# Window attention: mask seeding of the score banks as four 64×64 tile matmuls, with a second, half-swapped copy of the mask constant

A Trainium2 kernel in raw Bass, reviewed for correctness before it was run.

## The reference

~~~python
import numpy as np
import jax
import jax.numpy as jnp
def _softmax(x, axis=-1):
    return jax.nn.softmax(x, axis=axis)
def _gelu(x):
    return jax.nn.gelu(x, approximate=True)
def _silu(x):
    return jax.nn.silu(x)
def _sigmoid(x):
    return jax.nn.sigmoid(x)
def _layernorm(x, axis=-1, eps=1e-05):
    m = jnp.mean(x, axis=axis, keepdims=True)
    v = jnp.var(x, axis=axis, keepdims=True)
    return (x - m) / jnp.sqrt(v + eps)
def _scatter_add(tgt, idx, src, axis=0):
    return tgt.at[idx].add(src)
def _segment_sum(src, seg, n):
    return jax.ops.segment_sum(src, seg, n)
kernel_name = 'mk_sandwich_d1_jaxref_r8_d1d55c'
def setup_inputs(seed: int=0):
    np.random.seed(seed)
    _w = jnp.asarray
    def _L0_attn_setup():
        import math
        import jax, jax.numpy as jnp
        import numpy as np
        D_MODEL = 128
        N_HEADS = 16
        D_K = D_MODEL // N_HEADS
        D_C = 32
        B, S = (2, 256)
        key = jax.random.key(seed)
        ks = jax.random.split(key, 7)
        sd = lambda fan_in: 1.0 / math.sqrt(fan_in)
        return {'x': jax.random.normal(ks[0], (B, S, D_MODEL), dtype=jnp.float32), 'W_dq': jax.random.uniform(ks[1], (D_MODEL, D_C), minval=-sd(D_MODEL), maxval=sd(D_MODEL), dtype=jnp.float32), 'W_uq': jax.random.uniform(ks[2], (D_C, N_HEADS * D_K), minval=-sd(D_C), maxval=sd(D_C), dtype=jnp.float32), 'W_dkv': jax.random.uniform(ks[3], (D_MODEL, D_C), minval=-sd(D_MODEL), maxval=sd(D_MODEL), dtype=jnp.float32), 'W_uk': jax.random.uniform(ks[4], (D_C, N_HEADS * D_K), minval=-sd(D_C), maxval=sd(D_C), dtype=jnp.float32), 'W_uv': jax.random.uniform(ks[5], (D_C, N_HEADS * D_K), minval=-sd(D_C), maxval=sd(D_C), dtype=jnp.float32), 'W_o': jax.random.uniform(ks[6], (N_HEADS * D_K, D_MODEL), minval=-sd(N_HEADS * D_K), maxval=sd(N_HEADS * D_K), dtype=jnp.float32)}
    _L0_attn_in = _L0_attn_setup()
    def _L0_ffn_setup():
        import jax, jax.numpy as jnp
        import numpy as np
        DIM = 128
        DEPTH = 2
        HEADS = 8
        DIM_HEAD = 64
        WINDOW = 64
        INNER = HEADS * DIM_HEAD
        HID = int(DIM * 4 * 2 / 3)
        B, N = (2, 1024)
        QK_SCALE = 8.0
        def shift_token(t):
            t1, t2 = jnp.split(t, 2, axis=-1)
            t2 = jnp.pad(t2, ((0, 0), (1, 0), (0, 0)))[:, :-1]
            return jnp.concatenate([t1, t2], axis=-1)
        def l2norm(t):
            return t / jnp.clip(jnp.linalg.norm(t, axis=-1, keepdims=True), 1e-12)
        def rotate_half(x):
            x1, x2 = jnp.split(x, 2, axis=-1)
            return jnp.concatenate([-x2, x1], axis=-1)
        def rotary_xpos(q, k):
            n = q.shape[-2]
            half_idx = jnp.arange(0, DIM_HEAD, 2, dtype=jnp.float32)
            inv_freq = 1.0 / 10000.0 ** (half_idx / DIM_HEAD)
            t = jnp.arange(n, dtype=jnp.float32)
            freqs = t[:, None] * inv_freq[None, :]
            freqs = jnp.concatenate([freqs, freqs], axis=-1)
            base = (half_idx + 0.4 * DIM_HEAD) / (1.4 * DIM_HEAD)
            power = (t - n // 2) / float(WINDOW // 2)
            scale = base[None, :] ** power[:, None]
            scale = jnp.concatenate([scale, scale], axis=-1)
            cos, sin = (jnp.cos(freqs), jnp.sin(freqs))
            q = q * cos * scale + rotate_half(q) * sin * scale
            k = k * cos / scale + rotate_half(k) * sin / scale
            return (q, k)
        def local_attention(q, k, v):
            b, h, n, d = q.shape
            w = n // WINDOW
            bq = q.reshape(b, h, w, WINDOW, d) * QK_SCALE
            bk = k.reshape(b, h, w, WINDOW, d)
            bv = v.reshape(b, h, w, WINDOW, d)
            def look_around(t):
                p = jnp.pad(t, ((0, 0), (0, 0), (1, 0), (0, 0), (0, 0)))
                return jnp.concatenate([p[:, :, :w], p[:, :, 1:]], axis=3)
            bk, bv = (look_around(bk), look_around(bv))
            bt = jnp.arange(n).reshape(w, WINDOW)
            btp = jnp.pad(bt, ((1, 0), (0, 0)), constant_values=-1)
            btk = jnp.concatenate([btp[:w], btp[1:]], axis=1)
            sim = jnp.einsum('bhwid,bhwjd->bhwij', bq, bk)
            i = bt[:, :, None]
            j = btk[:, None, :]
            mask = (i < j) | (i > j + WINDOW) | (j == -1)
            sim = jnp.where(mask, -jnp.finfo(sim.dtype).max, sim)
            attn = jax.nn.softmax(sim, axis=-1)
            out = jnp.einsum('bhwij,bhwjd->bhwid', attn, bv)
            return out.reshape(b, h, n, d)
        def _layer(x, wqkv, qs, ksc, wo, lg, lb, w1, b1, w2, b2):
            b, n, _ = x.shape
            h = shift_token(x)
            qkv = h @ wqkv
            q, k, v = jnp.split(qkv, 3, axis=-1)
            to_heads = lambda t: t.reshape(b, n, HEADS, DIM_HEAD).transpose(0, 2, 1, 3)
            q, k, v = (to_heads(q), to_heads(k), to_heads(v))
            q = l2norm(q) * qs
            k = l2norm(k) * ksc
            q, k = rotary_xpos(q, k)
            o = local_attention(q, k, v)
            o = o.transpose(0, 2, 1, 3).reshape(b, n, INNER)
            x = x + o @ wo
            h = shift_token(x)
            mu = h.mean(-1, keepdims=True)
            var = h.var(-1, keepdims=True)
            h = (h - mu) / jnp.sqrt(var + 1e-05) * lg + lb
            h = h @ w1 + b1
            a, g = jnp.split(h, 2, axis=-1)
            h = a * jax.nn.gelu(g, approximate=False)
            x = x + h @ w2 + b2
            return x
        key = jax.random.key(seed)
        ks = jax.random.split(key, 6)
        return {'x': jax.random.normal(ks[0], (B, N, DIM), jnp.float32), 'wqkv': jax.random.normal(ks[1], (DEPTH, DIM, 3 * INNER), jnp.float32) * 0.02, 'q_scale': jnp.ones((DEPTH, DIM_HEAD), jnp.float32), 'k_scale': jnp.ones((DEPTH, DIM_HEAD), jnp.float32), 'wo': jax.random.normal(ks[2], (DEPTH, INNER, DIM), jnp.float32) * 0.02, 'ln_g': jnp.ones((DEPTH, DIM), jnp.float32), 'ln_b': jnp.zeros((DEPTH, DIM), jnp.float32), 'w1': jax.random.normal(ks[3], (DEPTH, DIM, 2 * HID), jnp.float32) * 0.02, 'b1': jnp.zeros((DEPTH, 2 * HID), jnp.float32), 'w2': jax.random.normal(ks[4], (DEPTH, HID, DIM), jnp.float32) * 0.02, 'b2': jnp.zeros((DEPTH, DIM), jnp.float32)}
    _L0_ffn_in = _L0_ffn_setup()
    _d = {'L0_attn_x': _L0_attn_in['x'], 'L0_attn_W_dq': _L0_attn_in['W_dq'], 'L0_attn_W_uq': _L0_attn_in['W_uq'], 'L0_attn_W_dkv': _L0_attn_in['W_dkv'], 'L0_attn_W_uk': _L0_attn_in['W_uk'], 'L0_attn_W_uv': _L0_attn_in['W_uv'], 'L0_attn_W_o': _L0_attn_in['W_o'], 'L0_ffn_wqkv': _L0_ffn_in['wqkv'], 'L0_ffn_q_scale': _L0_ffn_in['q_scale'], 'L0_ffn_k_scale': _L0_ffn_in['k_scale'], 'L0_ffn_wo': _L0_ffn_in['wo'], 'L0_ffn_ln_g': _L0_ffn_in['ln_g'], 'L0_ffn_ln_b': _L0_ffn_in['ln_b'], 'L0_ffn_w1': _L0_ffn_in['w1'], 'L0_ffn_b1': _L0_ffn_in['b1'], 'L0_ffn_w2': _L0_ffn_in['w2'], 'L0_ffn_b2': _L0_ffn_in['b2']}
    _x0 = _d['L0_attn_x']
    _d['L0_attn_x'] = jax.random.normal(jax.random.fold_in(jax.random.key(seed), 1), (4, 1024, 128), dtype=_x0.dtype)
    del _x0
    return _d
def reference(L0_attn_x, L0_attn_W_dq, L0_attn_W_uq, L0_attn_W_dkv, L0_attn_W_uk, L0_attn_W_uv, L0_attn_W_o, L0_ffn_wqkv, L0_ffn_q_scale, L0_ffn_k_scale, L0_ffn_wo, L0_ffn_ln_g, L0_ffn_ln_b, L0_ffn_w1, L0_ffn_b1, L0_ffn_w2, L0_ffn_b2):
    def _L0_attn_ref(x, W_dq, W_uq, W_dkv, W_uk, W_uv, W_o):
        import math
        import jax, jax.numpy as jnp
        import numpy as np
        D_MODEL = 128
        N_HEADS = 16
        D_K = D_MODEL // N_HEADS
        D_C = 32
        B, S = (2, 256)
        Bx, Sx, _ = x.shape
        c_q = x @ W_dq
        Q = (c_q @ W_uq).reshape(Bx, Sx, N_HEADS, D_K)
        c_kv = x @ W_dkv
        K = (c_kv @ W_uk).reshape(Bx, Sx, N_HEADS, D_K)
        V = (c_kv @ W_uv).reshape(Bx, Sx, N_HEADS, D_K)
        scores = jnp.einsum('bqhd,bkhd->bhqk', Q, K) / math.sqrt(D_K)
        causal = jnp.tril(jnp.ones((Sx, Sx), dtype=bool))
        scores = jnp.where(causal, scores, -jnp.inf)
        attn = jax.nn.softmax(scores, axis=-1)
        out = jnp.einsum('bhqk,bkhd->bqhd', attn, V).reshape(Bx, Sx, N_HEADS * D_K)
        return out @ W_o
    def _L0_ffn_ref(x, wqkv, q_scale, k_scale, wo, ln_g, ln_b, w1, b1, w2, b2):
        import jax, jax.numpy as jnp
        import numpy as np
        DIM = 128
        DEPTH = 2
        HEADS = 8
        DIM_HEAD = 64
        WINDOW = 64
        INNER = HEADS * DIM_HEAD
        HID = int(DIM * 4 * 2 / 3)
        B, N = (2, 1024)
        QK_SCALE = 8.0
        def shift_token(t):
            t1, t2 = jnp.split(t, 2, axis=-1)
            t2 = jnp.pad(t2, ((0, 0), (1, 0), (0, 0)))[:, :-1]
            return jnp.concatenate([t1, t2], axis=-1)
        def l2norm(t):
            return t / jnp.clip(jnp.linalg.norm(t, axis=-1, keepdims=True), 1e-12)
        def rotate_half(x):
            x1, x2 = jnp.split(x, 2, axis=-1)
            return jnp.concatenate([-x2, x1], axis=-1)
        def rotary_xpos(q, k):
            n = q.shape[-2]
            half_idx = jnp.arange(0, DIM_HEAD, 2, dtype=jnp.float32)
            inv_freq = 1.0 / 10000.0 ** (half_idx / DIM_HEAD)
            t = jnp.arange(n, dtype=jnp.float32)
            freqs = t[:, None] * inv_freq[None, :]
            freqs = jnp.concatenate([freqs, freqs], axis=-1)
            base = (half_idx + 0.4 * DIM_HEAD) / (1.4 * DIM_HEAD)
            power = (t - n // 2) / float(WINDOW // 2)
            scale = base[None, :] ** power[:, None]
            scale = jnp.concatenate([scale, scale], axis=-1)
            cos, sin = (jnp.cos(freqs), jnp.sin(freqs))
            q = q * cos * scale + rotate_half(q) * sin * scale
            k = k * cos / scale + rotate_half(k) * sin / scale
            return (q, k)
        def local_attention(q, k, v):
            b, h, n, d = q.shape
            w = n // WINDOW
            bq = q.reshape(b, h, w, WINDOW, d) * QK_SCALE
            bk = k.reshape(b, h, w, WINDOW, d)
            bv = v.reshape(b, h, w, WINDOW, d)
            def look_around(t):
                p = jnp.pad(t, ((0, 0), (0, 0), (1, 0), (0, 0), (0, 0)))
                return jnp.concatenate([p[:, :, :w], p[:, :, 1:]], axis=3)
            bk, bv = (look_around(bk), look_around(bv))
            bt = jnp.arange(n).reshape(w, WINDOW)
            btp = jnp.pad(bt, ((1, 0), (0, 0)), constant_values=-1)
            btk = jnp.concatenate([btp[:w], btp[1:]], axis=1)
            sim = jnp.einsum('bhwid,bhwjd->bhwij', bq, bk)
            i = bt[:, :, None]
            j = btk[:, None, :]
            mask = (i < j) | (i > j + WINDOW) | (j == -1)
            sim = jnp.where(mask, -jnp.finfo(sim.dtype).max, sim)
            attn = jax.nn.softmax(sim, axis=-1)
            out = jnp.einsum('bhwij,bhwjd->bhwid', attn, bv)
            return out.reshape(b, h, n, d)
        def _layer(x, wqkv, qs, ksc, wo, lg, lb, w1, b1, w2, b2):
            b, n, _ = x.shape
            h = shift_token(x)
            qkv = h @ wqkv
            q, k, v = jnp.split(qkv, 3, axis=-1)
            to_heads = lambda t: t.reshape(b, n, HEADS, DIM_HEAD).transpose(0, 2, 1, 3)
            q, k, v = (to_heads(q), to_heads(k), to_heads(v))
            q = l2norm(q) * qs
            k = l2norm(k) * ksc
            q, k = rotary_xpos(q, k)
            o = local_attention(q, k, v)
            o = o.transpose(0, 2, 1, 3).reshape(b, n, INNER)
            x = x + o @ wo
            h = shift_token(x)
            mu = h.mean(-1, keepdims=True)
            var = h.var(-1, keepdims=True)
            h = (h - mu) / jnp.sqrt(var + 1e-05) * lg + lb
            h = h @ w1 + b1
            a, g = jnp.split(h, 2, axis=-1)
            h = a * jax.nn.gelu(g, approximate=False)
            x = x + h @ w2 + b2
            return x
        for l in range(DEPTH):
            x = _layer(x, wqkv[l], q_scale[l], k_scale[l], wo[l], ln_g[l], ln_b[l], w1[l], b1[l], w2[l], b2[l])
        return x
    x = L0_attn_x
    x = x + _layernorm(_L0_attn_ref(_layernorm(x, axis=-1), L0_attn_W_dq, L0_attn_W_uq, L0_attn_W_dkv, L0_attn_W_uk, L0_attn_W_uv, L0_attn_W_o), axis=-1)
    x = x + _layernorm(_L0_ffn_ref(_layernorm(x, axis=-1), L0_ffn_wqkv, L0_ffn_q_scale, L0_ffn_k_scale, L0_ffn_wo, L0_ffn_ln_g, L0_ffn_ln_b, L0_ffn_w1, L0_ffn_b1, L0_ffn_w2, L0_ffn_b2), axis=-1)
    return x
_drawn_inputs = setup_inputs
def setup_inputs(seed=0):
    import zlib
    import numpy as np
    out = dict(_drawn_inputs(seed))
    spreads = {'L0_ffn_q_scale': (1.0, 0.6),
     'L0_ffn_k_scale': (1.0, 0.6),
     'L0_ffn_ln_g': (1.0, 0.6),
     'L0_ffn_ln_b': (0.0, 0.8),
     'L0_ffn_b1': (0.0, 0.8),
     'L0_ffn_b2': (0.0, 0.8)}
    factors = {'L0_ffn_w1': 7.511, 'L0_ffn_w2': 7.395}
    for name, (base, spread) in spreads.items():
        noise = np.random.default_rng([zlib.crc32(name.encode()), seed]).standard_normal(out[name].shape)
        drawn = base * np.exp(spread * noise) if base else spread * noise
        out[name] = jnp.asarray(drawn.astype(out[name].dtype))
    for name, factor in factors.items():
        out[name] = (out[name] * factor).astype(out[name].dtype)
    return out
~~~

## The kernel before

This version passed the check below.

Parts that the change does not touch are left out, as marked.

~~~python
from contextlib import ExitStack
import numpy as np
import concourse.bass as bass
from concourse import mybir
F32 = mybir.dt.float32
BF16 = mybir.dt.bfloat16
ALU = mybir.AluOpType
ACT = mybir.ActivationFunctionType
AX = mybir.AxisListType
B, S, D = 4, 1024, 128
P = 128
NT = B * S // P
TB = S // P
NCH = NT // 4
NH, DK, DC = 16, 8, 32
HG = 4
NG = NH // HG
NPAIR = 9
PARTS = 4
ROWS = NPAIR * DK
NM = 3 * HG
KROWS = ROWS + NM
VA = DK + 1
VPAD = 32 - VA
SCALE0 = float(1.0 / np.sqrt(np.float32(DK)))
NEG = -1e30
EPS = 1e-5
DEPTH, HEADS, DH, WIN = 2, 8, 64, 64
INNER = HEADS * DH
QK_SCALE = 8.0
KEYS = 3 * WIN
HID = int(D * 4 * 2 / 3)
HC = 114
HCS = [HC, HC, HID - 2 * HC]
# ... lines 35 to 40 left out
def load_group(sp, io, sb, b, g):
    into = sb["stack_in"][g]
    q_src = io["q_parts"][b, g].rearrange("a d j n -> (a d) (j n)").unsqueeze(1).broadcast_to((3 * DK, 3, HG * S))
    k_src = io["k_parts"][b, g].rearrange("d r j n -> (d r) (j n)").unsqueeze(0).broadcast_to((3, 3 * DK, HG * S))
    sp.dma_start(sb["qs"][0:ROWS, g, :, :], q_src).then_inc(into, 16)
    sp.dma_start(sb["ks"][0:ROWS, g, :, :], k_src).then_inc(into, 16)
def send_parts(sp, io, sb, c):
    pair, place, cols, parts_out = c // 2, c % PARTS, slice(512 * (c % 2), 512 * (c % 2) + 512), sb["parts_out"]
# ... lines 49 to 53 left out
def project(nc, io, sb):
    with ExitStack() as ctx:
        def tile(name, shape, dt=F32):
            return ctx.enter_context(nc.sbuf_tensor(name, shape, dt))
        def sem(name):
            return ctx.enter_context(nc.semaphore(name))
# ... lines 60 to 70 left out
        psT = ctx.enter_context(nc.psum_tensor("p_psT", [P, 2, 512], F32))
        psC = ctx.enter_context(nc.psum_tensor("p_psC", [P, 512], F32))
        psQK = ctx.enter_context(nc.psum_tensor("p_psQK", [P, 2, 512], F32))
        psV = ctx.enter_context(nc.psum_tensor("p_psV", [P, 512], F32))
# ... lines 75 to 198 left out
        def _(pe):
# ... lines 200 to 202 left out
            pe.matmul(psQK[:, 0, 0:D], w_downT[0:DC, :], sb["w_uq"][0:DC, :], start=True, stop=True)
            pe.matmul(psQK[:, 1, 0:2 * D], w_downT[DC:2 * DC, :], sb["w_ukv"][DC:2 * DC, :], start=True, stop=True).then_inc(w_done, 1)
            def transposes(c, par):
                at_least(pe, xn_done, 0, c, 1)
# ... lines 207 to 210 left out
            def heads(c, par):
# ... lines 212 to 214 left out
                for w in range(2):
                    if not isinstance(c, int) or c > 0:
                        pe.wait_ge(rem1_done, 2 * c + w - 1)
                    pe.matmul(psQK[:, w, :], w_heads[:, w, :], xnT[:, par, :], start=True, stop=True).then_inc(qk_done, 1)
                if not isinstance(c, int) or c > 0:
                    pe.wait_ge(v_copied, c)
# ... lines 221 to 224 left out
MAX_UNITS = [(i, j, kc) for i in range(TB) for j in range(HG) for kc in range(i // 4 + 1)]
EXP_GROUPS = [(qc, kt) for qc in range(2) for kt in range(4 * qc + 4)]
NMU, NGR = len(MAX_UNITS), len(EXP_GROUPS)
NM_A = sum(1 for i, _, _ in MAX_UNITS if i < 4)
NSTAGE = B * NG
AV_LAG = 2
LEAD, FAST, SKEW = 32, 8, 24
def max_until(G):
    return max(0, min(NSTAGE * NMU, LEAD + min(FAST * (G + 1), SKEW + HG * (G + 1))))
def max_group(u):
    G = -1
# ... lines 236 to 252 left out
def nm_slot(s, half):
    G = nm_turn_group(s, half)
    before = sum(1 for s2 in range(NSTAGE) for h2 in range(2) if nm_turn_group(s2, h2) < G)
    return slots_until(G + 1) + before
def max_slot(u):
    G = max_group(u)
    return u + sum(1 for e in range(NSTAGE) for qc in range(2) if o_turn_group(e, qc) < G)
def o_slot(e, qc):
    G = o_turn_group(e, qc)
# ... lines 262 to 264 left out
def attend(nc, io, sb):
    with ExitStack() as ctx:
        def tile(name, shape, dt=F32):
            return ctx.enter_context(nc.sbuf_tensor(name, shape, dt))
        def sem(name):
            return ctx.enter_context(nc.semaphore(name))
        NPROB, NRING, MRING = 5, 3, 4
# ... lines 272 to 279 left out
        psM = ctx.enter_context(nc.psum_tensor("a_psM", [P, MRING, 512], F32))
        psE = ctx.enter_context(nc.psum_tensor("a_psE", [P, NRING, 512], F32))
        psO = ctx.enter_context(nc.psum_tensor("a_psO", [P, 512], F32))
# ... lines 283 to 289 left out
        GROUPS = range(NSTAGE * NGR)
        @block.sync
        def _(sp):
            def send_maxima(s, half):
                sp.wait_ge(e_read, nm_slot(s, half) + 1)
                cols = slice(512 * half, 512 * half + 512)
                sp.dma_start(qs[ROWS:KROWS, s % NG, :, cols], nmT[:, s % 2, cols].unsqueeze(1).broadcast_to((NM, HG, 512))).then_inc(nm_in[half], 16)
            load_group(sp, io, sb, 0, 1)
            send_parts(sp, io, sb, 5)
# ... lines 299 to 317 left out
        def _(pe):
            def max_unit(u):
# ... lines 320 to 326 left out
                pe.matmul(out, qs[0:ROWS, g, j, i * P:(i + 1) * P], ks[0:ROWS, g, j, 512 * kc:512 * kc + n],
                          start=True, stop=True).then_inc(m_ready, 1)
            def score(G, j):
                e, (qc, kt) = G // NGR, EXP_GROUPS[G % NGR]
# ... lines 331 to 338 left out
                mm = pe.matmul(psE[:, r % NRING, j % share * w:(j % share + 1) * w], ks[0:KROWS, g, j, kt * P:(kt + 1) * P], qs[0:KROWS, g, j, q0:q0 + w],
                               start=True, stop=True)
                if j % share == share - 1:
                    mm.then_inc(e_ready, 1)
            def values(G):
# ... lines 344 to 348 left out
                if kt == 0:
                    ge(pe, o_copied, 2 * e + qc)
                col = ((e % NG) * NT + (e // NG) * TB + kt) * HG * VA
                for j in range(HG):
                    mm = pe.matmul(psO[32 * j:32 * j + 32, q0:512], v_flat[:, col + j * VA:col + j * VA + 32],
                                   prob[G % NPROB][:, j, 0:512 - q0], start=(kt == 0), stop=(kt == 4 * qc + 3),
                                   skip_group_check=True)
                mm.then_inc(av_done, 1)
            def turn_maxima(s, half):
# ... lines 358 to 360 left out
                for t in range(4):
                    i = 4 * half + t
                    mm = pe.transpose(psEb[0:NM, r % NRING, t * P:(t + 1) * P], nmp[:, s % 2, i, :, :].rearrange("p j a -> p (j a)"), sb["ident_b"])
                mm.then_inc(e_ready, 1)
            def turn_outputs(e, qc):
# ... lines 366 to 434 left out
        def _(pool):
            def mask(G):
                p = prob[G % NPROB][:, :, 0:P]
                pool.wait_ge(e_read, exp_slot(G, HG - 1) + 1)
                pool.affine_select(p, p, [[0, HG], [1, P]], ALU.is_ge, 0.0, base=0, channel_multiplier=-1).then_inc(masked, 1)
            def cut_maxima(s, half):
                step = (2 * s + half) * 3
                tiles = slice(4 * half, 4 * half + 4)
                whole = nm[:, s % 2, 0, tiles, :].rearrange("p i j -> p (i j)")
                part = [nmp[:, s % 2, tiles, :, a].rearrange("p i j -> p (i j)") for a in range(3)]
# ... lines 445 to 459 left out
            for G in GROUPS:
                e, n = G // NGR, G % NGR
                qc, kt = EXP_GROUPS[n]
                if kt >= 4 * qc:
                    mask(G)
                if n == 2 and e + 1 < NSTAGE:
                    cut_maxima(e + 1, 0)
# ... lines 467 to 469 left out
        def _(dve):
            dve.wait_ge(sb["const_in"], 64)
            def maximum(u):
# ... lines 473 to 479 left out
                if kc == i // 4:
                    dve.tensor_tensor_reduce(scores, scores, sb["mask_q"][:, 512 - n:512], -1.0, -3.0 * NEG, ALU.add, ALU.min, low).then_inc(m_read, 1)
                else:
                    dve.tensor_reduce(low, scores, AX.X, ALU.max, negate=True).then_inc(m_read, 1)
            def merge(s):
                dve.wait_ge(m_read, max_slot(s * NMU + NMU - 1) + 1)
                low = nm[:, s % 2, 0, 4:TB, :]
                dve.tensor_tensor(low, low, nm[:, s % 2, 1, 4:TB, :], ALU.min).then_inc(nm_merged, 1)
            def outputs(e, qc):
                r = o_slot(e, qc)
# ... lines 490 to 493 left out
                dve.wait_ge(rec_done, 2 * e + qc + 1)
                out = sb["o_tok"][:, b * TB + 4 * qc:b * TB + 4 * qc + 4, g * HG * DK:(g + 1) * HG * DK].rearrange("p t (j d) -> p t j d", d=DK)
                dve.tensor_tensor(out, ps[:, :, :, 0:DK], rec[:, qc, :, :].unsqueeze(3).broadcast_to((P, 4, HG, DK)), ALU.mult).then_inc(m_read, 1)
            for G in range(-1, NSTAGE * NGR):
                for u in range(max_until(G - 1) if G >= 0 else 0, max_until(G)):
# ... lines 499 to 506 left out
def pipelined(eng, n, ring, steps):
# ... lines 508 to 512 left out
    for s in range(n + deepest):
        slot(s, s % ring, False)
def at_least(eng, sem, base, t, k):
    if isinstance(t, int) and t + k <= 0:
        return
    eng.wait_ge(sem, base + t + k)
WINDOW_LOADS = 16 * (4 + 4 * DEPTH)
def load_window_weights(sp, io, sb):
    loads = [(sb["cos"], io["c_cos"]), (sb["sin"], io["c_sin"]), (sb["mask_w"], io["c_mask_w"]), (sb["carry"], io["c_carry"])]
    for l in range(DEPTH):
        loads += [(sb["wqkv"][:, l * 3 * INNER:(l + 1) * 3 * INNER], io["wqkv"][l]),
                  (sb["wo"][:, l * 4 * D:(l + 1) * 4 * D].rearrange("p (c n) -> p c n", n=D), io["wo"][l].rearrange("(c p) n -> p c n", p=P))]
        loads += [(sb["scales"][:, l, w, :], io[name][l:l + 1, :].broadcast_to((P, DH))) for w, name in ((0, "q_scale"), (1, "k_scale"))]
    for dst, src in loads:
        sp.dma_start(dst, src).then_inc(sb["w_in"], 16)
def load_mlp_weights(nc, sp, io, sb, layer):
# ... lines 529 to 534 left out
    with nc.allow_non_contiguous_dma("a bias to a partition each"):
        for w in range(2):
            for c in range(3):
                sp.dma_start(b1[0:HCS[c], w, c:c + 1], b1_l[w, c * HC:c * HC + HCS[c]].unsqueeze(1)).then_inc(w_in, 16)
        sp.dma_start(sb["lg"], io["ln_g"][layer].unsqueeze(1)).then_inc(w_in, 16)
        sp.dma_start(sb["lb"], io["ln_b"][layer].unsqueeze(1)).then_inc(w_in, 16)
    sp.dma_start(sb["b2"], io["b2"][bass.ds(layer, 1), :].broadcast_to((P, D))).then_inc(w_in, 16)
    sp.dma_start(sb["shift"], io["c_shift"]).then_inc(w_in, 16)
    sp.dma_start(sb["carry_m"], io["c_carry_m"]).then_inc(w_in, 16)
def mix(nc, io, sb):
    with ExitStack() as ctx:
        def tile(name, shape, dt=F32):
            return ctx.enter_context(nc.sbuf_tensor(name, shape, dt))
        def sem(name):
            return ctx.enter_context(nc.semaphore("m_" + name))
# ... lines 550 to 556 left out
        psT = ctx.enter_context(nc.psum_tensor("m_psT", [P, 2, 512], F32))
        psA = ctx.enter_context(nc.psum_tensor("m_psA", [P, 4, 512], F32))
# ... lines 559 to 571 left out
        def _(pe):
# ... lines 573 to 579 left out
            def project_out(c, r):
                at_least(pe, oT_copied, 0, c, 1)
                at_least(pe, an_done, 0, c, -3)
                for t in range(4):
                    i = pe.matmul(psA[:, r, t * P:(t + 1) * P], ocT[:, r % 2, t, :], sb["w_o"], start=True, stop=True)
                i.then_inc(a_done, 1)
            pipelined(pe, NCH, 4, [(1, turn), (1, project_out)])
# ... lines 587 to 645 left out
def window(nc, io, sb, layer):
    base = layer * NT
    with ExitStack() as ctx:
        def tile(name, shape, dt=F32):
            return ctx.enter_context(nc.sbuf_tensor(f"{name}{layer}", shape, dt))
        def sem(name):
            return sb["kept"]("w_" + name)
        wqkv, wo = sb["wqkv"], sb["wo"]
        cos, sin = tile("w_cos", [P, TB, 2, DH]), tile("w_sin", [P, TB, 2, DH])
        hT = tile("w_hT", [P, 2, P + 1])
        sq = tile("w_sq", [P, 2 * INNER])
# ... lines 657 to 659 left out
        rot = tile("w_rot", [P, 2, 2 * INNER])
        qT, kT = tile("w_qT", [P, 2, 4, P]), tile("w_kT", [P, 2, 4, WIN + S])
        v = [tile(f"w_v{r}_", [P, INNER]) for r in range(4)]
        vb = [tile(f"w_vb{r}_", [P, INNER]) for r in range(4)]
# ... lines 664 to 668 left out
        psQK = ctx.enter_context(nc.psum_tensor(f"w_psQK_{layer}", [P, 2, 512], F32))
        psV = ctx.enter_context(nc.psum_tensor(f"w_psV_{layer}", [P, 512], F32))
        psT = ctx.enter_context(nc.psum_tensor(f"w_psT_{layer}", [P, 2, 512], F32))
        psS = ctx.enter_context(nc.psum_tensor(f"w_psS_{layer}", [P, 2, 512], F32))
        psO = ctx.enter_context(nc.psum_tensor(f"w_psO_{layer}", [P, 512], F32))
# ... lines 674 to 687 left out
            eng.wait_ge(s, base * 2 + t * 2 + k)
        def slots(eng, slot):
            for s in range(-2, NT + 3):
                slot(s)
        @block.sync
        def _(sp):
            def spread_v(t, r):
                at_least(sp, v_copied, base, t, 1)
                halves(sp, av_done, t, -4)
                sp.dma_start(vb[r][WIN:P, :], v[r][0:WIN, :]).then_inc(vb_in[r], 16)
                sp.dma_start(vb[(r + 1) % 4][0:WIN, :], v[r][WIN:P, :]).then_inc(vb_in[r], 16)
            sp.wait_ge(zeroed, layer * 4 + 4)
            for t in range(NT):
                if t == 8:
                    load_mlp_weights(nc, sp, io, sb, layer)
                spread_v(t, t % 4)
        @block.tensor
        def _(pe):
            def turn_x(t, r):
                at_least(pe, pT_copied[0], base, t, -4)
                at_least(pe, hT_copied, base, t, 0)
                pe.transpose(psT[:, 0, 0:P], sb["xf"][:, t, :], sb["ident"]).then_inc(xT_done, 1)
            def project_qk(t, r, w):
                if w == 0:
                    at_least(pe, hT_copied, base, t, 1)
                    at_least(pe, carried, base, t, 1)
                    at_least(pe, raw_done, base, t, 0)
                    at_least(pe, t1_done, base, t, 0)
                pe.matmul(psQK[:, w, :], hT[:, r % 2, 0:P], wqkv[:, bass.ds(layer * (3 * INNER) + w * INNER, INNER)], start=True, stop=True).then_inc(qk_done, 1)
            def project_v(t, r):
                at_least(pe, v_copied, base, t, 0)
                pe.matmul(psV[:, :], hT[:, r % 2, 0:P], wqkv[:, bass.ds(layer * (3 * INNER) + 2 * INNER, INNER)], start=True, stop=True).then_inc(v_done, 1)
            def turn_qk(t, r):
                at_least(pe, unit_done, base, t, 1)
                at_least(pe, hT_copied, base, t, 4 if not isinstance(t, int) else min(4, NT - t))
                at_least(pe, pT_copied[1], base, t, -1)
                for w in range(2):
                    for c in range(4):
                        i = pe.transpose(psT[:, w, c * P:(c + 1) * P], rot[:, r % 2, w * INNER + c * P:w * INNER + (c + 1) * P], sb["ident"])
                i.then_inc(qkT_done, 1)
            def mask_scores(t, r):
                halves(pe, exp_done, t, 0)
                for w in range(2):
                    pe.matmul(psS[:, w, :].rearrange("p (c k) -> p c k", c=4), sb["ident_b"],
                              sb["mask_w"][:, t % TB, :].unsqueeze(1).broadcast_to((P, 4, P)), start=True, stop=False, skip_group_check=True)
            def scores(t, r):
                p = r % 2
                at_least(pe, qT_copied, base, t, 1)
                at_least(pe, kT_copied, base, t, 1)
                half, first = t // TB % 2, t % TB * P
                for c in range(4):
                    cols = slice(c * P, (c + 1) * P)
                    for u in range(2):
                        for w in range(2):
                            rows = slice(DH * w, DH * w + DH)
                            i = pe.matmul(psS[WIN * u:WIN * u + WIN, w, cols], qT[rows, p, c, WIN * u:WIN * u + WIN],
                                          kT[rows, half, c, first + WIN * u:first + WIN * u + P], start=False, stop=True, skip_group_check=True)
                i.then_inc(s_done, 2)
            def turn_p(t, r, b):
                p = r % 2
                at_least(pe, prob_done, base, t, 1)
                at_least(pe, qT_copied if b == 0 else kT_copied, base, t, 1 if t == NT - 1 else 2)
                for i4 in range(4):
                    i = pe.transpose(psT[:, b, i4 * P:(i4 + 1) * P], prob[:, p, i4 % 2, 2 * b + i4 // 2, :], sb["ident"])
                i.then_inc(pT_done[b], 1)
            def values(t, r, b):
                at_least(pe, pT_copied[b], base, t, 1)
                if b == 0:
                    at_least(pe, xf_done, base, t, 0)
                    pe.wait_ge(vb_in[r], (base + t - r) * 8 + 32)
                    if not isinstance(t, int) or t > 0:
                        rb = (r - 1) % 4
                        pe.wait_ge(vb_in[rb], (base + t - 1 - rb) * 8 + 32)
                for u, src in ((0, vb[r]), (1, v[r])):
                    for i4 in range(4):
                        h = 4 * b + i4
                        c, w = h // 2, h % 2
                        i = pe.matmul(psO[DH * w:DH * w + DH, c * P + WIN * u:c * P + WIN * (u + 1)], src[:, h * DH:(h + 1) * DH],
                                      pT[:, b, i4, WIN * u:WIN * (u + 1)], start=True, stop=True, skip_group_check=True)
                i.then_inc(av_done, 1)
            def out(t, r):
                at_least(pe, oT_copied, base, t, 1)
                for c in range(4):
                    i = pe.matmul(psO[:, 0:P], oT[:, c, :], wo[:, bass.ds(layer * (4 * D) + c * D, D)], start=(c == 0), stop=(c == 3), skip_group_check=True)
                i.then_inc(y_done, 1)
            def slot(s):
                def runs(t):
# ... lines 775 to 801 left out
        def _(act):
            def copy_hT(t, r):
# ... lines 804 to 806 left out
                at_least(act, carried, base, t, 0)
                act.activation(hT[0:WIN, p, 0:P], psT[0:WIN, 0, 0:P], ACT.Copy)
                act.activation(hT[WIN:P, p, 1:P + 1], psT[WIN:P, 0, 0:P], ACT.Copy).then_inc(hT_copied, 1)
            def copy_raw(t, r):
                halves(act, qk_done, t, 2)
# ... lines 812 to 826 left out
            def exps(t, r, w):
                p = r % 2
                halves(act, bias_done, t, w + 1)
                for c in range(4):
                    n = 4 * w + c
                    i = act.activation(prob[:, p, w, c, :], psS[:, w, c * P:(c + 1) * P], ACT.Exp,
                                       bias=bias[:, p, n:n + 1], accum_out=den[:, p, n:n + 1])
                i.then_inc(exp_done, 1)
# ... lines 835 to 865 left out
        def _(pool):
            def rotate(t, r):
# ... lines 868 to 870 left out
                for half in range(2):
                    for w in range(2):
                        tab = sin[:, t % TB, w, half * 32:half * 32 + 32].unsqueeze(1).broadcast_to((P, HEADS, 32))
                        i = pool.tensor_tensor(out[:, w, :, half, :], src[:, w, :, 1 - half, :], tab, ALU.mult)
                i.then_inc(t2_done, 1)
# ... lines 876 to 888 left out
        def _(dve):
            dve.memset(hT[WIN:P, 1, P:P + 1], 0.0).then_inc(zeroed, 1)
            dve.memset(kT[:, :, :, 0:WIN], 0.0).then_inc(zeroed, 1)
            dve.memset(vb[0][0:WIN, :], 0.0).then_inc(zeroed, 1)
            dve.memset(ss[:, :, :, 1], 1e-24).then_inc(zeroed, 1)
            dve.wait_ge(w_in, WINDOW_LOADS)
            for w in range(2):
                sc = sb["scales"][:, bass.ds(layer, 1), w, :].broadcast_to((P, TB, DH))
                dve.tensor_tensor(cos[:, :, w, :], sb["cos"][:, :, w, :], sc, ALU.mult).then_inc(tables, 1)
                for half in range(2):
                    sc = sb["scales"][:, bass.ds(layer, 1), w, 32 - 32 * half:64 - 32 * half].broadcast_to((P, TB, 32))
                    part = slice(32 * half, 32 * half + 32)
                    dve.tensor_tensor(sin[:, :, w, part], sb["sin"][:, :, w, part], sc, ALU.mult).then_inc(tables, 1)
            dve.wait_ge(zeroed, layer * 4 + 4)
            dve.wait_ge(tables, layer * 6 + 6)
            def carry(t, r):
                p = r % 2
                at_least(dve, hT_copied, base, t, 0)
                at_least(dve, v_done, base, t, -1)
                dve.tensor_scalar(hT[WIN:P, p, 0:1], hT[WIN:P, 1 - p, P:P + 1], sb["carry"][WIN:P, bass.ds(t % TB, 1)], None,
                                  ALU.mult).then_inc(carried, 1)
            def sums(t, r):
# ... lines 911 to 915 left out
            def cosines(t, r):
                at_least(dve, raw_done, base, t, 1)
                at_least(dve, rot_done, base, t, -1)
                dve.tensor_tensor(t1[:, r % 2, :].rearrange("p (w h d) -> p w h d", w=2, d=DH), psQK[:, :, :].rearrange("p w (h d) -> p w h d", d=DH),
                                  cos[:, t % TB, :, :].unsqueeze(2).broadcast_to((P, 2, HEADS, DH)), ALU.mult).then_inc(t1_done, 1)
            def normalise(t, r):
                p = r % 2
                at_least(dve, rn_done, base, t, 1)
                at_least(dve, rot_done, base, t, 1)
                both = rot[:, p, :].rearrange("p (h d) -> p h d", d=DH)
                dve.tensor_tensor(both, both, rn[:, p, :].unsqueeze(2).broadcast_to((P, 16, DH)), ALU.mult).then_inc(unit_done, 1)
            def copy_kT(t, r):
                at_least(dve, qkT_done, base, t, 1)
                dve.tensor_copy(kT[:, t // TB % 2, :, WIN + t % TB * P:WIN + t % TB * P + P],
                                psT[:, 1, :].rearrange("p (c n) -> p c n", c=4)).then_inc(kT_copied, 1)
            def maxima(t, r, w):
                p = r % 2
                halves(dve, s_done, t, w + 1)
                ns = slice(4 * w, 4 * w + 4)
                halves(dve, exp_done, t, w - 3)
                dve.tensor_reduce(bias[:, p, ns], psS[:, w, :].rearrange("p (c k) -> p c k", c=4), AX.X, ALU.max, negate=True).then_inc(bias_done, 1)
            def copy_pT(t, r):
                at_least(dve, pT_done[1], base, t, 1)
                halves(dve, av_done, t, 0)
                dve.tensor_copy(pT[:, 1, :, :], psT[:, 1, :].rearrange("p (b n) -> p b n", b=4)).then_inc(pT_copied[1], 1)
            def divide(t, r):
# ... lines 942 to 945 left out
                pr = prob[:, p, :, :, :].rearrange("p w c k -> p (w c) k")
                dve.tensor_tensor(pr, pr, rden[:, p, :].unsqueeze(2).broadcast_to((P, HEADS, P)), ALU.mult).then_inc(prob_done, 1)
            def residual(t, r):
                at_least(dve, y_done, base, t, 1)
# ... lines 950 to 974 left out
def mlp(nc, io, sb, layer):
    base = layer * NCH
    with ExitStack() as ctx:
        def tile(name, shape, dt=F32):
            return ctx.enter_context(nc.sbuf_tensor(f"{name}{layer}", shape, dt))
# ... lines 980 to 985 left out
        gate, act_t = tile("f_gate", [HC, 3, 512]), tile("f_act", [HC, 2, 3, 512])
        last = tile("f_last", [P, NCH + 1, WIN])
        psH = ctx.enter_context(nc.psum_tensor(f"f_psH_{layer}", [P, 2, 512], F32))
        psT = ctx.enter_context(nc.psum_tensor(f"f_psT_{layer}", [P, 512], F32))
        psU = ctx.enter_context(nc.psum_tensor(f"f_psU_{layer}", [P, 3, 512], F32))
        psY = ctx.enter_context(nc.psum_tensor(f"f_psY_{layer}", [P, 2, 512], F32))
# ... lines 992 to 1000 left out
        LOADS = 16 * 14
        @block.tensor
        def _(pe):
            def shift_half(c, r):
                p = r % 2
                at_least(pe, hn_done, base, c, -1)
                out = psH[:, p, 0:4 * WIN].rearrange("p (t d) -> p t d", t=4)
                pe.matmul(out, shift[:, :], sb["xf"][:, bass.ts(c, 4), WIN:D], start=True, stop=False, skip_group_check=True)
                pe.matmul(out[:, 0, :], carry[:, :], last[:, c, :], start=False, stop=False, skip_group_check=True)
                pe.matmul(out[:, 1:4, :], carry[:, :], sb["xf"][:, bass.ds(c * 4, 3), WIN:D], start=False, stop=True, skip_group_check=True).then_inc(shifted, 1)
            def turn(c, r):
                at_least(pe, hn_done, base, c, 1)
# ... lines 1013 to 1016 left out
            def up(c, r):
                at_least(pe, hT_done, base, c, 1)
                n = 0
                for m in range(3):
                    for w in (1, 0):
                        units(pe, gate_done if (n - 3) % 2 == 0 else act_done, c, (n - 3) // 2 + 1)
                        M = HCS[m]
                        pe.matmul(psU[0:M, n % 3, :], w1[:, w * HID + m * HC:w * HID + m * HC + M], hT[:, r % 2, :],
                                  start=True, stop=True).then_inc(u_done, 1)
                        n += 1
            def down(c, r):
# ... lines 1028 to 1030 left out
                for t in range(4):
                    for m in range(3):
                        M = HCS[m]
# ... lines 1034 to 1049 left out
        def _(act):
# ... lines 1051 to 1055 left out
            def gelu(c, r):
                for m in range(3):
                    M = HCS[m]
# ... lines 1059 to 1063 left out
        def _(dve):
            def statistics(c, r):
                p = r % 2
                at_least(dve, shifted, base, c, 1)
                for t in range(4):
                    dve.bn_stats(stats[:, p, t, 0, :], sb["xf"][:, c * 4 + t, 0:WIN])
                    i = dve.bn_stats(stats[:, p, t, 1, :], psH[:, p, t * WIN:(t + 1) * WIN])
                i.then_inc(stats_done, 1)
                at_least(dve, stats_done, base, c, 1)
# ... lines 1073 to 1076 left out
            def norm(c, r):
# ... lines 1078 to 1080 left out
                for t in range(4):
                    dve.tensor_scalar(hn[:, p, t, 0:WIN], sb["xf"][:, c * 4 + t, 0:WIN], mv[:, p, t, 0:1], rstd[:, p, t:t + 1], ALU.subtract, ALU.mult)
                    i = dve.tensor_scalar(hn[:, p, t, WIN:D], psH[:, p, t * WIN:(t + 1) * WIN], mv[:, p, t, 0:1], rstd[:, p, t:t + 1], ALU.subtract, ALU.mult)
                i.then_inc(hn_done, 1)
            def gated(c, r):
                p = r % 2
                for m in range(3):
                    M = HCS[m]
# ... lines 1089 to 1094 left out
            def residual(c, r):
# ... lines 1096 to 1098 left out
                at_least(dve, y_added, base, c, 1)
                dve.tensor_tensor(xs, xs, b2[:, :].unsqueeze(1).broadcast_to((P, 4, D)), ALU.add).then_inc(xf_done, 1)
            dve.memset(last[:, :, :], 0.0).then_inc(last_set, 1)
            dve.wait_ge(last_set, layer * 3 + 1)
            src = sb["xf"].rearrange("p (b u t) n -> p b u t n", b=B, u=2)[:, :, 0, 3, WIN:D]
            dst = last[:, 0:NCH, :].rearrange("p (b u) n -> p b u n", u=2)[:, :, 1, :]
            dve.tensor_copy(dst, src).then_inc(last_set, 2)
            dve.wait_ge(w_in, (layer + 1) * LOADS)
            pipelined(dve, NCH, 2, [(3, residual), (0, statistics), (2, gated), (0, norm)])
def last_norm(nc, io, sb):
    with ExitStack() as ctx:
        def tile(name, shape, dt=F32):
            return ctx.enter_context(nc.sbuf_tensor(name, shape, dt))
        def sem(name):
            return ctx.enter_context(nc.semaphore("l_" + name))
# ... lines 1114 to 1155 left out
                i.then_inc(yn_done, 1)
                at_least(dve, yn_done, 0, c, 1)
                if not isinstance(c, int) or c >= 2:
                    dve.wait_ge(y_out[p], (c - p) * 8)
                dve.tensor_tensor(y[:, p, :, :], yn[:, p, :, :], sb["x"][:, bass.ts(c, 4), :], ALU.add).then_inc(y_done, 1)
            pipelined(dve, NCH, 2, [(0, moments), (1, finish)])
def latent_attention_and_window_layers(nc, io):
    io["q_parts"] = nc.dram_tensor("q_parts", (B, NG, 3, DK, HG, S), BF16).ap()
    io["k_parts"] = nc.dram_tensor("k_parts", (B, NG, DK, 3, HG, S), BF16).ap()
    with ExitStack() as ctx:
        def tile(name, shape, dt=F32):
            return ctx.enter_context(nc.sbuf_tensor(name, shape, dt))
        sb = {
            "x": tile("x_sb", [P, NT, D])[:, :, :],
            "ident": tile("ident", [P, P])[:, :],
            "ident_b": tile("ident_b", [P, P], BF16)[:, :],
            "mhalf": tile("mhalf", [P, 16])[:, :],
            "eps": tile("eps", [P, 16])[:, :],
            "spare": tile("spare", [P, 1])[:, :],
            "carry": tile("carry", [P, TB])[:, :],
            "xf": tile("xf_sb", [P, NT, D])[:, :, :],
            "o_tok": tile("o_tok", [P, NT, D])[:, :, :],
            "w_o": tile("w_o", [P, D])[:, :],
        }
        with ExitStack() as first:
            def early(name, shape, dt=F32):
                return first.enter_context(nc.sbuf_tensor(name, shape, dt))[:]
            sb["mask_q"] = early("mask_q", [P, 512], BF16)
            sb["mask_k"] = early("mask_k", [P, P], BF16)
            sb["w_down"] = early("w_down", [P, 2 * DC])
            sb["w_uq"] = early("w_uq", [DC, D])
            sb["w_ukv"] = early("w_ukv", [2 * DC, 2 * D])
            sb["v_flat"] = early("v_all", [P, NG * NT * HG * VA + VPAD])
            sb["v_all"] = sb["v_flat"][:, 0:NG * NT * HG * VA].rearrange("p (g t a) -> p g t a", g=NG, t=NT)
            sb["qs"] = early("a_qs", [KROWS, NG, HG, S], BF16)
            sb["ks"] = early("a_ks", [KROWS, NG, HG, S], BF16)
            sb["const_in"] = ctx.enter_context(nc.semaphore("const_in"))
            sb["parts"] = early("p_parts", [P, PARTS, 2, 3, 512], BF16)
            sb["parts_out"] = [ctx.enter_context(nc.semaphore(f"parts_out{par}")) for par in range(PARTS)]
            sb["stack_in"] = [ctx.enter_context(nc.semaphore(f"stack_in{g}")) for g in range(NG)]
            project(nc, io, sb)
            attend(nc, io, sb)
        sb["mask_w"] = tile("mask_w", [P, TB, P], BF16)[:, :, :]
        sb["wqkv"], sb["wo"] = tile("w_wqkv", [P, DEPTH * 3 * INNER])[:, :], tile("w_wo", [P, DEPTH * 4 * D])[:, :]
        sb["scales"] = tile("w_scales", [P, DEPTH, 2, DH])[:, :, :, :]
        sb["cos"], sb["sin"] = tile("cos_given", [P, TB, 2, DH])[:, :, :, :], tile("sin_given", [P, TB, 2, DH])[:, :, :, :]
        sb["w_in"], sb["f_in"] = ctx.enter_context(nc.semaphore("w_w_in")), ctx.enter_context(nc.semaphore("f_w_in"))
        sb["w1"], sb["w2"] = tile("f_w1", [P, 2 * HID])[:, :], tile("f_w2", [HC, 3, D])[:, :, :]
        sb["b1"], sb["b2"] = tile("f_b1", [HC, 2, 3])[:, :, :], tile("f_b2", [P, D])[:, :]
        sb["lg"], sb["lb"] = tile("f_lg", [P, 1])[:, :], tile("f_lb", [P, 1])[:, :]
        sb["shift"], sb["carry_m"] = tile("f_shift", [P, P])[:, :], tile("f_carry", [P, P])[:, :]
        named = {}
        def kept(name):
            if name not in named:
                named[name] = ctx.enter_context(nc.semaphore(name))
            return named[name]
        sb["kept"] = kept
        mix(nc, io, sb)
        for layer in range(DEPTH):
            window(nc, io, sb, layer)
            mlp(nc, io, sb, layer)
        last_norm(nc, io, sb)
def constants():
    bf, f = mybir.dt.np(BF16), np.float32
    c = {"c_ident": np.eye(P, dtype=f), "c_ident_b": np.eye(P).astype(bf)}
    i, j = np.arange(P)[:, None], np.arange(P)[None, :]
    c["c_mask_q"] = np.concatenate([np.zeros((P, 512 - P)), np.where(j > i, NEG, 0.0)], axis=1).astype(bf)
    c["c_mask_k"] = np.where(i > j, NEG, 0.0).astype(bf)
    sel = np.zeros((KROWS - ROWS, NG, HG, S), bf)
    for h in range(HG):
        sel[3 * h:3 * h + 3, :, h, :] = 1
    c["c_sel"] = sel
    ok = (i % WIN <= j) & (j <= i % WIN + WIN)
    mask = np.broadcast_to(ok[:, None, :], (P, TB, P)).copy()
    mask[:WIN, 0, :WIN] = False
    c["c_mask_w"] = np.where(mask, 0.0, NEG).astype(bf)
    c["c_carry"] = np.broadcast_to((np.arange(TB) > 0).astype(f), (P, TB)).copy()
    c["c_shift"] = np.eye(P, k=1, dtype=f)
    c["c_carry_m"] = np.zeros((P, P), f)
    c["c_carry_m"][P - 1, 0] = 1
    half = np.arange(0, DH, 2, dtype=f)
    inv = (f(1.0) / np.power(f(10000.0), half / f(DH))).astype(f)
    t = np.arange(S, dtype=f)
    freqs = (t[:, None] * inv[None, :]).astype(f)
    base = ((half + f(0.4 * DH)) / f(1.4 * DH)).astype(f)
    power = ((t - f(S // 2)) / f(WIN // 2)).astype(f)
    scale = np.power(base[None, :], power[:, None]).astype(f)
    cos, sin = np.cos(freqs).astype(f), np.sin(freqs).astype(f)
    two = lambda a, b: np.concatenate([a, b], axis=-1)
    cosines = np.stack([two(cos * scale, cos * scale) * f(QK_SCALE), two(cos / scale, cos / scale)], 1)
    sines = np.stack([two(-sin * scale, sin * scale) * f(QK_SCALE), two(-sin / scale, sin / scale)], 1)
    for name, x in (("c_cos", cosines), ("c_sin", sines)):
        c[name] = np.ascontiguousarray(x.reshape(TB, P, 2, DH).transpose(1, 0, 2, 3).astype(f))
    return c
_INS = {"x": "L0_attn_x", "W_dq": "L0_attn_W_dq", "W_uq": "L0_attn_W_uq", "W_dkv": "L0_attn_W_dkv",
        "W_uk": "L0_attn_W_uk", "W_uv": "L0_attn_W_uv", "W_o": "L0_attn_W_o", "wqkv": "L0_ffn_wqkv",
        "q_scale": "L0_ffn_q_scale", "k_scale": "L0_ffn_k_scale", "wo": "L0_ffn_wo", "ln_g": "L0_ffn_ln_g",
        "ln_b": "L0_ffn_ln_b", "w1": "L0_ffn_w1", "b1": "L0_ffn_b1", "w2": "L0_ffn_w2", "b2": "L0_ffn_b2"}
def kernel(**inputs):
    import concourse.bacc as bacc
    from concourse.bass_utils import run_bass_kernel_spmd as run
    nc = bacc.Bacc("TRN2", target_bir_lowering=False, num_devices=1)
    nc.disable_value_cache = True
    arrays, io = {}, {}
    given = {short: np.ascontiguousarray(inputs[name]) for short, name in _INS.items()}
    for short, a in {**given, **constants()}.items():
        arrays["in_" + short] = a
        io[short] = nc.dram_tensor("in_" + short, a.shape, mybir.dt.from_np(a.dtype), kind="ExternalInput").ap()
    io["out"] = nc.dram_tensor("out_x", (B, S, D), F32, kind="ExternalOutput").ap()
    latent_attention_and_window_layers(nc, io)
    return run(nc, [arrays], core_ids=[0]).results[0]["out_x"]
~~~

## The change

The mask is put into the score banks `psS` by an identity matmul before the scores are accumulated on top. The old form used the whole 128×128 array twice, once per bank. The new form uses four 64×64 matmuls, one for each output half `u` and bank `w`, placed with `u ^ w` so that they occupy four different array tiles and can overlap. The mask constant gains a copy with its halves swapped, so that each tile finds the rows it needs on its own partitions.

~~~diff
--- before.py
+++ after.py
@@ -726,11 +726,13 @@
                         i = pe.transpose(psT[:, w, c * P:(c + 1) * P], rot[:, r % 2, w * INNER + c * P:w * INNER + (c + 1) * P], sb["ident"])
                 i.then_inc(qkT_done, 1)
             def mask_scores(t, r):
                 halves(pe, exp_done, t, 0)
-                for w in range(2):
-                    pe.matmul(psS[:, w, :].rearrange("p (c k) -> p c k", c=4), sb["ident_b"],
-                              sb["mask_w"][:, t % TB, :].unsqueeze(1).broadcast_to((P, 4, P)), start=True, stop=False, skip_group_check=True)
+                for u in range(2):
+                    for w in range(2):
+                        at, into = slice(WIN * (u ^ w), WIN * (u ^ w) + WIN), slice(WIN * u, WIN * u + WIN)
+                        pe.matmul(psS[into, w, :].rearrange("p (c k) -> p c k", c=4), sb["ident_b"][at, at],
+                                  sb["mask_w"][at, w, t % TB, :].unsqueeze(1).broadcast_to((WIN, 4, P)), start=True, stop=False, skip_group_check=True)
             def scores(t, r):
                 p = r % 2
                 at_least(pe, qT_copied, base, t, 1)
                 at_least(pe, kT_copied, base, t, 1)
@@ -1194,9 +1196,9 @@
             sb["parts_out"] = [ctx.enter_context(nc.semaphore(f"parts_out{par}")) for par in range(PARTS)]
             sb["stack_in"] = [ctx.enter_context(nc.semaphore(f"stack_in{g}")) for g in range(NG)]
             project(nc, io, sb)
             attend(nc, io, sb)
-        sb["mask_w"] = tile("mask_w", [P, TB, P], BF16)[:, :, :]
+        sb["mask_w"] = tile("mask_w", [P, 2, TB, P], BF16)[:, :, :, :]
         sb["wqkv"], sb["wo"] = tile("w_wqkv", [P, DEPTH * 3 * INNER])[:, :], tile("w_wo", [P, DEPTH * 4 * D])[:, :]
         sb["scales"] = tile("w_scales", [P, DEPTH, 2, DH])[:, :, :, :]
         sb["cos"], sb["sin"] = tile("cos_given", [P, TB, 2, DH])[:, :, :, :], tile("sin_given", [P, TB, 2, DH])[:, :, :, :]
         sb["w_in"], sb["f_in"] = ctx.enter_context(nc.semaphore("w_w_in")), ctx.enter_context(nc.semaphore("f_w_in"))
@@ -1227,9 +1229,10 @@
     c["c_sel"] = sel
     ok = (i % WIN <= j) & (j <= i % WIN + WIN)
     mask = np.broadcast_to(ok[:, None, :], (P, TB, P)).copy()
     mask[:WIN, 0, :WIN] = False
-    c["c_mask_w"] = np.where(mask, 0.0, NEG).astype(bf)
+    masks = np.where(mask, 0.0, NEG).astype(bf)
+    c["c_mask_w"] = np.stack([masks, np.concatenate([masks[WIN:], masks[:WIN]])], axis=1)
     c["c_carry"] = np.broadcast_to((np.arange(TB) > 0).astype(f), (P, TB)).copy()
     c["c_shift"] = np.eye(P, k=1, dtype=f)
     c["c_carry_m"] = np.zeros((P, P), f)
     c["c_carry_m"][P - 1, 0] = 1
~~~

## The check

The check is the build for the chip, then a run in the instruction-level simulator with its race detector on. The run must end, and the outputs must be finite and agree with the reference within bounds. The ways it can end:

A. it passes
B. a data race: two accesses to the same memory (SBUF, PSUM or DRAM) that nothing orders, a PSUM bank conflict among them
C. a semaphore race: a wait that different increments can meet, or an increment or clear that is not ordered with a wait and can change what the wait sees
D. deadlock or hang: instructions wait on each other for ever, whether the build finds the cycle, the simulator stops, or the run times out
E. NaN or inf turns up in an output or on the way
F. wrong values: finite, but they differ from the reference by more than the check allows
G. a read of memory that was never written or still holds another tile's data, or an access out of bounds
H. the build refuses the kernel: no space, an operand or instruction that the hardware rules do not allow, or a check of the builder such as low-precision accumulation
I. the chip stops the program with an error

## The review, before the run

**PE row tiles into one bank (least trusted).** The four mask matmuls use these positions:
- (u0,w0): rows 0, columns 0, bank 0.
- (u0,w1): rows 64, columns 0, bank 1.
- (u1,w0): rows 64, columns 64, bank 0.
- (u1,w1): rows 0, columns 64, bank 1.

No two of them share a bank and quadrant. They do put two row tiles into one bank at different quadrants. The Trainium skill's PSUM page measures the collision per bank × quadrant, but it also quotes a stricter rule per bank.

`scores` uses row tile `w` for bank `w`. For u=1 it therefore reaches partitions 64–127 of a bank from the other row tile than the mask did, and no semaphore lies between the two. Score (u1,w0) needs tile (0,64), which mask (u1,w1) occupies. That mask was issued after mask (u1,w0), and the skill's TensorE page has matmuls start and finish in program order. Mask-then-score on PE alone was also the order before. A checker that treats row tiles as unordered would object here.

**Accumulation bits.** Each matmul with `start=True` clears bank `w` on the two quadrants it writes and sets bits over all 512 columns. (u1,w) touches quadrants 2–3 only, so it does not undo (u0,w). `attend` already depends on this: four `start=(kt == 0)` matmuls go to `psO[32*j:32*j+32, ...]` in one bank and later accumulate. The score matmuls with `start=False` then add to the mask. Safe.

**Mask values.** `ident_b[at, at]` is a diagonal block, hence a 64×64 identity.
- For w=0, `at` is half u of the plain copy, giving mask half u.
- For w=1, `at` is half 1−u of the swapped copy, whose half 1−u holds mask half u.

All four cases are right, including the special block `mask[:WIN, 0, :WIN] = False`.

**Shapes and dtypes.** `np.stack(..., axis=1)` gives (128, 2, 8, 128) in bf16, contiguous, matching `[P, 2, TB, P]`. `sb["mask_w"][at, w, t % TB, :]` is (64, 128); `unsqueeze(1)` and the broadcast give (64, 4, 128), equal to the rearranged output. Here `t` is a Python integer, from `for s in range(-2, NT + 3)`. Both operands are bf16 and start at the same partition, 0 or 64. `scores` already uses all four tile positions.

**Readers of psS.** `halves(pe, exp_done, t, 0)` still waits for both exponentials of tile t−1. Each of those waits on `bias_done`, so the maxima have been read too. No mask matmul is moved ahead of that wait. Safe.

**Semaphores.** Neither the old nor the new mask matmuls increment anything. `i.then_inc(s_done, 2)` stays on the last score matmul. The number of loads is unchanged: 4 + 2·4 = 12, and `WINDOW_LOADS` is 16·12. No count changes, so no new deadlock.

**Load of the mask.** The same single DMA and `w_in` wait cover the larger tile, 4 KiB per partition. Both copies are written in full, so nothing uninitialised is read.

**SBUF space.** The mask costs 2 KiB more per partition.
- The outer tiles take about 49 KiB, and the tiles from `mask_w` to the MLP weights about 35 KiB with the larger mask.
- The window phase takes about 114 KiB, counting `kT` at 34 KiB, `v` and `vb` at 16 KiB, and an estimate for the tiles not shown.
- The total is near 198 KiB against roughly 208 KiB usable. `attend`, which passed, comes out fuller by the same count.

The later tiles move by 2 KiB but stay behind the same phase boundaries.

**Numerics.** One times −1e30 in bf16, or zero, arrives as before. The other products are zero times finite values, and no NaN can appear.

Chances: A 67, B 17, C 1, D 1, E 1, F 5, G 1, H 5, I 2.

Forecast: A.

## The result

The version failed with a data race.

~~~text
PsumBankConflict: PSUM bank conflict (core 0): PE WRITE(w_psS_0) and the earlier PE WRITE(w_psS_0) both use PSUM bank 5, partitions 64-95, and nothing orders them: the earlier instruction is PE instruction #2730 and engine PE is only synchronized with PE instructions through #2727. PSUM collision: two Tensor Engine matmuls from different row tiles (stationary operands at SBUF partitions 64 and 0, tiling mode 64x64) write the same PSUM bank quadrant (partitions 64-127 and 64-127) without ordering. The PE array runs different row tiles of one tiling mode concurrently; on trn2 this is NRT error 1004 (PSUM_COLLISION) at 4 or more fp32 columns per matmul and silently wrong sums at 1-2 columns. Order the two with a semaphore wait, or put them on different banks. (neuron-cc's scheduler fences such pairs, in a pass concourse does not run; Tile serializes the accesses to each PSUM bank.)
Prior Instruction I-10041 :  PE Matmult out=[dt.float32@w_psS_0_set+65536:[[1024, 64], [1, 512]]] in=[dt.bfloat16@mask_w_set+131072:[[2048, 64], [0, 4], [1, 128]], dt.bfloat16@ident_b_set+8256:[[128, 64], [1, 64]]] start_tensor_calc=True stop_tensor_calc=False tile_size=(64, 64) tile_position=(64, 64) 
Current Instruction I-10047 :  PE Matmult out=[dt.float32@w_psS_0_set+65536:[[1024, 64], [1, 128]]] in=[dt.float32@w_kT0_set+64:[[8704, 64], [1, 128]], dt.float32@w_qT0_set+64:[[1024, 64], [1, 64]]] start_tensor_calc=False stop_tensor_calc=True tile_size=(64, 64) tile_position=(0, 64) 
~~~

## The repair

A later version passed the same check. Against the failing version:

~~~diff
--- before.py
+++ after.py
@@ -723,21 +723,21 @@
                 at_least(pe, pT_copied[1], base, t, -1)
                 for w in range(2):
                     for c in range(4):
                         i = pe.transpose(psT[:, w, c * P:(c + 1) * P], rot[:, r % 2, w * INNER + c * P:w * INNER + (c + 1) * P], sb["ident"])
                 i.then_inc(qkT_done, 1)
             def mask_scores(t, r):
                 halves(pe, exp_done, t, 0)
                 for u in range(2):
                     for w in range(2):
-                        at, into = slice(WIN * (u ^ w), WIN * (u ^ w) + WIN), slice(WIN * u, WIN * u + WIN)
+                        at, into = slice(WIN * w, WIN * w + WIN), slice(WIN * u, WIN * u + WIN)
                         pe.matmul(psS[into, w, :].rearrange("p (c k) -> p c k", c=4), sb["ident_b"][at, at],
-                                  sb["mask_w"][at, w, t % TB, :].unsqueeze(1).broadcast_to((WIN, 4, P)), start=True, stop=False, skip_group_check=True)
+                                  sb["mask_w"][at, u, t % TB, :].unsqueeze(1).broadcast_to((WIN, 4, P)), start=True, stop=False, skip_group_check=True)
             def scores(t, r):
                 p = r % 2
                 at_least(pe, qT_copied, base, t, 1)
                 at_least(pe, kT_copied, base, t, 1)
                 half, first = t // TB % 2, t % TB * P
                 for c in range(4):
                     cols = slice(c * P, (c + 1) * P)
                     for u in range(2):
                         for w in range(2):
@@ -1225,19 +1225,19 @@
     c["c_mask_k"] = np.where(i > j, NEG, 0.0).astype(bf)
     sel = np.zeros((KROWS - ROWS, NG, HG, S), bf)
     for h in range(HG):
         sel[3 * h:3 * h + 3, :, h, :] = 1
     c["c_sel"] = sel
     ok = (i % WIN <= j) & (j <= i % WIN + WIN)
     mask = np.broadcast_to(ok[:, None, :], (P, TB, P)).copy()
     mask[:WIN, 0, :WIN] = False
     masks = np.where(mask, 0.0, NEG).astype(bf)
-    c["c_mask_w"] = np.stack([masks, np.concatenate([masks[WIN:], masks[:WIN]])], axis=1)
+    c["c_mask_w"] = np.stack([np.tile(masks[WIN * u:WIN * u + WIN], (2, 1, 1)) for u in range(2)], axis=1)
     c["c_carry"] = np.broadcast_to((np.arange(TB) > 0).astype(f), (P, TB)).copy()
     c["c_shift"] = np.eye(P, k=1, dtype=f)
     c["c_carry_m"] = np.zeros((P, P), f)
     c["c_carry_m"][P - 1, 0] = 1
     half = np.arange(0, DH, 2, dtype=f)
     inv = (f(1.0) / np.power(f(10000.0), half / f(DH))).astype(f)
     t = np.arange(S, dtype=f)
     freqs = (t[:, None] * inv[None, :]).astype(f)
     base = ((half + f(0.4 * DH)) / f(1.4 * DH)).astype(f)
~~~

## Which parts matter

Each of these was run through the same check:

- only the part of the repair at lines 732 to 734 (from `at, into = slice(WIN * (u ^ w), WIN * (u ^ w) + WIN), slice(WIN * u, W`) of the failing version: passed the check
- only the part of the repair at lines 1234 to 1234 (from `c["c_mask_w"] = np.stack([masks, np.concatenate([masks[WIN:], masks[:W`) of the failing version: failed with a data race, as before

## Why

**Cause.** The row tile of a matmul follows from the SBUF partitions on which its operands start. `scores` reads `qT[rows, ...]` and `kT[rows, ...]` with `rows = slice(DH * w, DH * w + DH)`, so every score write into bank `w` of `psS` comes from row tile 64·w. The changed `mask_scores` takes its operands from `at = slice(WIN * (u ^ w), ...)`, so its row tile is 64·(u^w).

| output half u, bank w | mask row tile | score row tile |
|---|---|---|
| 0, 0 | 0 | 0 |
| 0, 1 | 64 | 64 |
| 1, 0 | 64 | 0 |
| 1, 1 | 0 | 64 |

For u=1 the mask and the scores write the same partitions 64–127 of the same bank from different row tiles.

**The message.**
- The earlier matmul writes `w_psS_0_set+65536`. With a row of 1024 that is partition 64, w=0. It reads `mask_w_set+131072`, which is partition 64 with w=0 and `t % TB` = 0, and stands at `tile_position=(64, 64)`. It is the mask matmul u=1, w=0.
- The later one reads `w_kT0_set+64` and `w_qT0_set+64`, starting at partition 0. Both offsets mean c=0, u=1, and `first` is 0. It stands at `tile_position=(0, 64)` and is the score matmul u=1, w=0.

This is the first mismatched row of the table in the order of the score loop. In row (1,1) the same mismatch stands by reading; the tool stopped before it.

**Why nothing orders them.** Between mask and scores PE waits on `qT_copied` and `kT_copied`. Those reach back only to earlier PE work: PE is synchronized through #2727, and the mask is #2730. The mask matmuls increment no semaphore. The old mask used the whole array and no 64×64 row tile. The tool's rule concerns row tiles of one tiling mode, and that version passed.

**The repair.** Lines 732 to 734 alone passed. With `at = slice(WIN * w, ...)`, mask and scores in bank `w` use the same row tile for both values of u. This cures the conflict rather than hiding it, because no second row tile writes the bank between the `exp_done` waits. The four masks still occupy four different array tiles.

**The constant.** Line 1234 alone failed as before, so it plays no part in the race. By reading it belongs to the new index `sb["mask_w"][at, u, ...]`. Call the halves of the mask M0 and M1. The repaired constant holds Mu in both halves of copy u, so every read gives Mu.

With the old constant, half w of copy u gives M0, M1, M1, M0 for (u,w) = (0,0), (0,1), (1,0), (1,1), where M0, M0, M1, M1 are needed. Both w=1 reads are then swapped. M0 and M1 differ only through `mask[:WIN, 0, :WIN] = False`, so the error falls on odd heads of the first tile of each batch.

That partial version nevertheless passed. Its pass therefore does not show its mask to be right; the check let this error through. Why its bounds do so is not settled by what is shown.

## On a chip

The Trainium skill's page "PSUM — Partial Sum Buffer" reports, as measured, that two TensorE writes from different row tiles of one tiling mode into one bank and quadrant raise error 1004 at 4 or more fp32 columns, and these matmuls write 512 and 128. So harm is possible on a chip, but whether this pair really overlaps in time, with other matmuls between them, is not shown.

## The review in hindsight

The review found the exact place and chose another letter. It wrote that for u=1 `scores` reaches partitions 64–127 "from the other row tile than the mask did, and no semaphore lies between the two", and that "A checker that treats row tiles as unordered would object here." It gave B 17 and forecast A.

The step that went wrong is the closing argument: "the skill's TensorE page has matmuls start and finish in program order. Mask-then-score on PE alone was also the order before." Together with the tile (0,64) that mask (u1,w1) occupies, this was taken as order enough for the check. It may describe the timing on a chip, which nothing shown here tests, but the tool counts no such order and asks for a semaphore wait or different banks. The TensorE page also describes matmuls in different row tiles as overlapping, with starts about 4 ns apart, and the PSUM page names different row tiles in one bank and quadrant as a collision.

The comparison with the old code also fails, because the old mask used the full array and had no row tile to mismatch. The review checked the four masks against each other ("No two of them share a bank and quadrant") and then mask against score, where it found the mismatch. Setting `WIN * (u ^ w)` beside `DH * w` for u=1 shows it before any run; given the collision on the PSUM page, the missing wait between the two was reason to forecast B.

Its check of mask values was correct for the version under review.

## What to carry to other kernels

When a matmul is split into array tiles, list row tile, bank and output partitions for every PE write that shares the bank, including the accumulating matmuls in other functions. Two different row tiles of one tiling mode on one bank and quadrant need a semaphore wait or an explicit drain between them, or different banks, or operands placed so that the row tiles agree; this check does not count program order on PE as that order.

When operand placement and a constant's layout change together, check the constant by index arithmetic. The partial run here passed although its mask halves are swapped for some heads.
